# A change to a kernel

A Trainium2 kernel in raw Bass. Each change is traced through the code before it is run; then its result is given, and at the end why.

## The inputs

The reference program's inputs, by name, type and shape:

~~~text
L0_attn_x: float32 [4, 512, 256]
L0_attn_Wq: float32 [256, 256]
L0_attn_Wk: float32 [256, 256]
L0_attn_Wv: float32 [256, 256]
L0_attn_Wo: float32 [256, 256]
L0_ffn_gate_w: float32 [16, 256]
L0_ffn_expert_gate_up: float32 [16, 352, 256]
L0_ffn_expert_down: float32 [16, 256, 176]
L0_ffn_shared_gate_up: float32 [1408, 256]
L0_ffn_shared_down: float32 [256, 704]
L0_ffn_shared_gate_vec: float32 [1, 256]
~~~

## The kernel

This version passes the check below. Parts that the changes do not touch are left out, as marked.

~~~python
from contextlib import ExitStack
import concourse.bass as bass
from concourse import mybir
P = 128
B, S, D = 4, 512, 256
H, DH = 16, 16
TB = S // P
NT = B * TB
KT = D // P
E, K, I, SI = 16, 4, 176, 704
EPS = 1e-5
SLOTS = 6
SR = SLOTS * DH
MR = 3
QR = SR + MR
OCT = 8
QUAD = 4
GC = E + 1
GU = 2 * KT * P
SH = -(-SI // P)
LCOLS = KT * 2 * I + D
SCOLS = LCOLS + D
WCOLS = SCOLS + LCOLS
PAGES = (B * S * K - E) // P + E
ORDER_S = [0, B - 1, 1, 2]
XIN, YOUT, STORE_LAG = 4, 4, 8
NEG = -1e30
ALU = mybir.AluOpType
ACT = mybir.ActivationFunctionType
AX = mybir.AxisListType
F32 = mybir.dt.float32
F32R = mybir.dt.float32r
BF16 = mybir.dt.bfloat16
Q_HI, Q_MID, Q_LOW = slice(0, 3), slice(3, 6, 2), 4
K_HI, K_MID, K_LOW = slice(2, 5), slice(0, 6, 5), 1
SLOT_HI, SLOT_MID = 2, 5
MAXU = [(0, 0, 8, 4), (1, 0, 4, 2), (1, 4, 4, 2)] + [(i, h, 2, 1) for i in (2, 3) for h in range(0, OCT, 2)]
SCU = [(0, 0, 2), (0, 2, 2), (1, 0, 2), (1, 2, 2), (2, 0, 4), (3, 0, 4)]
SC_LAST = [1, 3, 4, 5]
A_USERS = {"max": "D", "mturn": "A", "score": "A", "norm": "D", "turn1": "AD"}
P_USERS = {"turn": "AD", "qk": "D", "v": "A", "stack": "A"}
M_USERS = {"wo": "A", "turn2": "AD", "logit": "A", "lturn": "D"}
P_KINDS = {"xn", "turn", "qk", "v", "rot", "high", "split", "stack"}
M_KINDS = {"wo", "stat", "add", "xn2", "turn2", "logit", "lturn"}
def users_of(item):
    if item[0] == "stack" and item[2] == 3:
        return "D"
    return A_USERS.get(item[0]) or M_USERS.get(item[0]) or P_USERS.get(item[0], "")
def apart(eng):
    eng.nop(nofuse=True)
ORDER = [
    ("xn", 0), ("max", 0, 0), ("max", 0, 1), ("max", 0, 2), ("max", 0, 3), ("max", 0, 4), ("max", 0, 5), ("xn", 1),
    ("max", 0, 6), ("max", 0, 7), ("turn", 0), ("max", 0, 8), ("max", 0, 9), ("qk", 0), ("max", 0, 10), ("turn", 1),
    ("msplit", 0), ("wo",), ("max", 1, 0), ("xn", 2), ("qk", 1), ("xn", 3), ("mturn", 0), ("rot", 0), ("max", 1, 1),
    ("high", 0), ("vmove",), ("rot", 1), ("max", 1, 2), ("v", 0), ("high", 1), ("max", 1, 3), ("split", 0),
    ("turn", 2), ("score", 0, 0), ("score", 0, 1), ("stat",), ("v", 1), ("score", 0, 2), ("turn", 3),
    ("score", 0, 3), ("qk", 2), ("max", 1, 4), ("pv", 0, 0), ("stack", 0, 0), ("max", 1, 5), ("stack", 0, 1),
    ("score", 0, 4), ("pv", 0, 1), ("split", 1), ("score", 0, 5), ("v", 2), ("score", 1, 0), ("score", 1, 1),
    ("add",), ("pv", 0, 2), ("stack", 0, 2), ("score", 1, 2), ("pv", 0, 3), ("score", 1, 3), ("copy", 0),
    ("pv", 1, 0), ("rot", 2), ("stack", 0, 3), ("stack", 1, 0), ("score", 1, 4), ("max", 1, 6), ("max", 1, 7),
    ("high", 2), ("stack", 1, 1), ("max", 1, 8), ("max", 1, 9), ("pv", 1, 1), ("max", 1, 10), ("msplit", 1),
    ("stack", 1, 2), ("xn2",), ("score", 1, 5), ("qk", 3), ("pv", 1, 2), ("rot", 3), ("mturn", 1), ("pv", 1, 3),
    ("norm", 0), ("copy", 1), ("turn2",), ("v", 3), ("split", 2), ("stack", 1, 3), ("high", 3), ("score", 2, 0),
    ("logit",), ("score", 2, 1), ("score", 2, 2), ("stack", 2, 0), ("score", 2, 3), ("pv", 2, 0), ("score", 2, 4),
    ("split", 3), ("stack", 2, 1), ("norm", 1), ("pv", 2, 1), ("score", 2, 5), ("score", 3, 0), ("score", 3, 1),
    ("pv", 2, 2), ("pv", 2, 3), ("score", 3, 2), ("score", 3, 3), ("stack", 2, 2), ("pv", 3, 0), ("score", 3, 4),
    ("score", 3, 5), ("stack", 2, 3), ("copy", 2), ("pv", 3, 1), ("turn1", 0), ("stack", 3, 0), ("pv", 3, 2),
    ("pv", 3, 3), ("norm", 2), ("copy", 3), ("stack", 3, 1), ("norm", 3), ("stack", 3, 2), ("stack", 3, 3),
    ("lturn",), ("turn1", 1),
]
AP_ORDER = [
    ("xn", 0), ("xn", 1), ("max", 0, 0), ("max", 0, 1), ("max", 0, 2), ("max", 0, 3), ("max", 0, 4), ("max", 0, 5),
    ("turn", 0), ("max", 0, 6), ("max", 0, 7), ("vmove",), ("max", 0, 8), ("max", 0, 9), ("max", 0, 10),
    ("msplit", 0), ("turn", 1), ("qk", 0), ("rot", 0), ("mturn", 0), ("max", 1, 0), ("max", 1, 1), ("max", 1, 2),
    ("qk", 1), ("high", 0), ("xn", 2), ("score", 0, 0), ("max", 1, 3), ("v", 0), ("score", 0, 1), ("rot", 1),
    ("v", 1), ("score", 0, 2), ("split", 0), ("max", 1, 4), ("turn", 2), ("pv", 0, 0), ("max", 1, 5), ("max", 1, 6),
    ("high", 1), ("qk", 2), ("score", 0, 3), ("xn", 3), ("score", 0, 4), ("stack", 0, 0), ("rot", 2), ("max", 1, 7),
    ("turn", 3), ("score", 0, 5), ("pv", 0, 1), ("stack", 0, 1), ("score", 1, 0), ("split", 1), ("stack", 0, 2),
    ("max", 1, 8), ("pv", 0, 2), ("pv", 0, 3), ("score", 1, 1), ("stack", 0, 3), ("high", 2), ("max", 1, 9),
    ("max", 1, 10), ("msplit", 1), ("stack", 1, 0), ("score", 1, 2), ("pv", 1, 0), ("stack", 1, 1), ("v", 2),
    ("mturn", 1), ("score", 1, 3), ("stack", 1, 2), ("score", 1, 4), ("qk", 3), ("score", 1, 5), ("copy", 0),
    ("pv", 1, 1), ("score", 2, 0), ("rot", 3), ("score", 2, 1), ("pv", 1, 2), ("split", 2), ("stack", 1, 3),
    ("score", 2, 2), ("pv", 1, 3), ("score", 2, 3), ("norm", 0), ("copy", 1), ("pv", 2, 0), ("high", 3), ("norm", 1),
    ("score", 2, 4), ("stack", 2, 0), ("score", 2, 5), ("pv", 2, 1), ("score", 3, 0), ("pv", 2, 2), ("score", 3, 1),
    ("score", 3, 2), ("pv", 2, 3), ("split", 3), ("stack", 2, 1), ("score", 3, 3), ("pv", 3, 0), ("score", 3, 4),
    ("stack", 2, 2), ("copy", 2), ("score", 3, 5), ("pv", 3, 1), ("stack", 2, 3), ("turn1", 0), ("pv", 3, 2),
    ("stack", 3, 0), ("norm", 2), ("pv", 3, 3), ("copy", 3), ("stack", 3, 1), ("stack", 3, 2), ("norm", 3),
    ("stack", 3, 3), ("turn1", 1), ("v", 3),
]
P_ORDER = [
    ("xn", 0), ("xn", 1), ("turn", 0), ("xn", 2), ("turn", 1), ("qk", 0), ("v", 0), ("rot", 0), ("turn", 2),
    ("xn", 3), ("high", 0), ("qk", 1), ("v", 1), ("rot", 1), ("v", 2), ("split", 0), ("turn", 3), ("high", 1),
    ("qk", 2), ("rot", 2), ("split", 1), ("stack", 0, 0), ("stack", 0, 1), ("stack", 0, 2), ("stack", 0, 3),
    ("qk", 3), ("high", 2), ("rot", 3), ("stack", 1, 0), ("stack", 1, 1), ("stack", 1, 2), ("split", 2),
# ... lines 95 to 97 left out
AM_ORDER = [
# ... lines 99 to 111 left out
class Segment:
    def __init__(self, items, start):
# ... lines 114 to 116 left out
        for item in items:
# ... lines 118 to 125 left out
            self.upto[item] = dict(n)
            self.order[ring].append(item)
        self.total = n
    def at(self, kind, item):
        return self.start[kind] + self.upto[item][kind]
    def after(self):
        return {k: self.start[k] + self.total[k] for k in self.total}
FREE = {"a": 0, "aA": 1, "aD": 1, "p": 0, "pA": 0, "pD": 0}
A_RING, P_RING = 2, 2
def segments():
    start, out = FREE, []
    for items in [P_ORDER, AP_ORDER] + [ORDER] * (B - 2) + [AM_ORDER]:
        seg = Segment(items, start)
        assert seg.total["a"] % A_RING == 0 and seg.total["p"] % P_RING == 0
        start = seg.after()
        out.append(seg)
    return out
def attention_block(nc, t, x_in, wqkv_in, wo_in, gw_in, rope_in):
    with ExitStack() as ctx:
        def sb(name, shape, dt=F32):
            return ctx.enter_context(nc.sbuf_tensor(name, shape, dt))
        def sem(name):
            return ctx.enter_context(nc.semaphore(name))
        a_ps = ctx.enter_context(nc.psum_tensor("a_ps", [P, A_RING, 2, 512], F32))
        a16 = a_ps[:].rearrange("p r b n -> p r (b n)").bitcast(BF16)
        p_ps = ctx.enter_context(nc.psum_tensor("p_ps", [P, P_RING, 512], F32))
        p16 = p_ps[:].bitcast(BF16)
        att_ps = ctx.enter_context(nc.psum_tensor("att_ps", [P, 2, 512], F32))
# ... lines 154 to 162 left out
        QT = sb("QT", [P, 2, H, S], BF16)
        KTt = sb("KTt", [P, 2, H, S], BF16)
        V = sb("V", [P, TB, H, 2 * DH])
# ... lines 166 to 236 left out
        def unit(seg, item):
            ring, n = seg.index[item]
            return (seg.start[ring] + n) % (A_RING if ring == "a" else P_RING)
        def wait_unit(eng, seg, item):
            ring = seg.index[item][0]
            eng.wait_ge(ready[ring], seg.at(ring, item))
        def run(eng, emit):
            for n, seg in enumerate(segments()):
                a = n - 1 if n > 0 else None
                p = n if n < B else None
                m = n - 2 if n > 1 else None
                for item in seg.items:
                    emit(seg, item, a, p, m)
        def heads(ap):
            return ap.rearrange("p (h d) -> p h d", d=DH)
        def pairs(ap):
            return ap.rearrange("p (h i e) -> p h i e", i=DH // 2, e=2)
        def slots(ap):
            return ap.rearrange("p h (s d) -> p h s d", d=DH)
        def move_stack(eng, copy, sem_used, seg, item, p):
            s, c = item[1:]
            wait_unit(eng, seg, item)
            dst = (QT if c < 2 else KTt)[0:SR, p % 2, (c % 2) * OCT:(c % 2 + 1) * OCT, s * P:(s + 1) * P]
            copy(dst, p16[0:SR, unit(seg, item), :].rearrange("p (h n) -> p h n", h=OCT)).then_inc(sem_used, 1)
        @block.sync
        def _(sp):
# ... lines 263 to 271 left out
            sp.dma_start(t["xs"].rearrange("(n p) d -> p n d", p=P),
                         zeros[:].unsqueeze(1).to_broadcast([P, PAGES, D])).then_inc(t["xs_zeroed"], 16)
            def emit(seg, item, a, p, m):
                kind = item[0]
                if kind == "mturn":
                    g = item[1]
                    sp.wait_ge(a_act, seg.at("aA", item))
                    for part in range(MR):
                        sp.dma_start(QT[SR + part:SR + part + 1, a % 2, g * OCT:(g + 1) * OCT, :],
                                     nT[part * OCT:(part + 1) * OCT, :]).then_inc(nrows_in[g], 16)
# ... lines 282 to 284 left out
        def _(pool):
            def scales(n):
                c = slice(0, TB) if n == 0 else slice(TB, NT)
                pool.wait_ge(var_ready, n + 1)
                pool.tensor_scalar(rs[:, c], mv[:, c, 1], EPS, None, ALU.add).then_inc(eps_added, 1)
                pool.wait_ge(eps_added, n + 1)
                pool.tensor_tensor(rs[:, c], rs[:, c], power[:, 0:c.stop - c.start], ALU.pow).then_inc(root_ready, 1)
# ... lines 292 to 308 left out
            def emit(seg, item, a, p, m):
                kind = item[0]
                if kind == "rot":
                    s = item[1]
                    pool.wait_ge(p_dve, seg.at("pD", ("qk", s)))
                    pool.tensor_tensor(rot[:, s % 2, :], rot[:, s % 2, :], rest[:, s % 2, :],
                                       ALU.add).then_inc(roped, 1)
                    if a is None and s == TB - 1:
                        scales(1)
                elif kind == "split":
# ... lines 319 to 321 left out
                    for h, low in ((0, Q_LOW), (H, K_LOW)):
                        pool.tensor_tensor(sk[:, h:h + H, low, :], r[:, h:h + H, :], sk[:, h:h + H, SLOT_MID, :],
                                           ALU.subtract).then_inc(low_ready, 1)
                elif kind == "vmove" and a == 0:
                    before = [it[0] for it in seg.items[:seg.items.index(item)]]
                    pool.wait_ge(roped, TB + before.count("rot"))
# ... lines 328 to 346 left out
        def _(act):
# ... lines 348 to 350 left out
            def emit(seg, item, a, p, m):
# ... lines 352 to 356 left out
                elif kind == "v":
                    wait_unit(act, seg, item)
                    if item[1] == 0 and a is not None:
                        act.wait_ge(v_moved, a + 1)
                    nc.scalar.copy(Vn[:, item[1]], heads(p_ps[:, unit(seg, item), 0:D])).then_inc(p_act, 1)
                elif kind == "high":
# ... lines 363 to 367 left out
                    for h, where in ((0, Q_HI), (H, K_HI)):
                        src = r[:, h:h + H, :].unsqueeze(2).to_broadcast([P, H, 3, DH])
                        nc.scalar.copy(sk[:, h:h + H, where, :], src).then_inc(high_ready, 1)
                    if a is None and s == TB - 1:
                        act.wait_ge(mix_in_sem, 32)
                        nc.scalar.copy(wo_hi[:], ws_wo).then_inc(w_hi, 1)
                        nc.scalar.copy(gw_hi[:], ws_gw).then_inc(w_hi, 1)
                elif kind == "stack" and "A" in users_of(item):
                    move_stack(act, nc.scalar.copy, p_act, seg, item, p)
                elif kind == "vmove":
# ... lines 378 to 422 left out
        def _(dve):
            x_all = t["x"]
            dve.nop(nofuse=True).then_inc(a_dve, 1)
            def statistics(n):
                tiles = range(0, TB) if n == 0 else range(TB, NT)
                for i in tiles:
                    if i % TB == 0:
                        dve.wait_ge(x_in_sem[i // TB], 16)
                    ins = nc.vector.bn_stats(stats[:, i, :], x_all[:, i, :])
                ins.then_inc(stat_step, 1)
                dve.wait_ge(stat_step, n + 1)
                for i in tiles:
                    ins = nc.vector.bn_aggr(mv[:, i, :], stats[:, i, :])
                ins.then_inc(var_ready, 1)
            def weights_low(lo, staging, hi):
                nc.vector.tensor_tensor(lo[:], staging, hi[:].bitcast(F32), ALU.subtract).then_inc(w_lo, 1)
            statistics(0)
            dve.wait_ge(root_ready, 1)
            def moments(rows, before):
                for s in range(TB):
                    ins = nc.vector.bn_stats(mstats[:, s, :], rows[:, s, :])
                ins.then_inc(mstep, 1)
                dve.wait_ge(mstep, before + 1)
                for s in range(TB):
                    ins = nc.vector.bn_aggr(mmv[:, s, :], mstats[:, s, :])
                ins.then_inc(mvar_ready, 1)
            def emit(seg, item, a, p, m):
                kind = item[0]
                if kind == "xn":
# ... lines 452 to 454 left out
                    row = p * TB + s
                    if s == 0 and a is not None:
                        dve.wait_ge(root_ready, 2)
                    xr, mean, scale = x_all[:, row, :], mv[:, row, 0:1], rs[:, row:row + 1]
                    nc.vector.tensor_scalar(xn[:, s % 2, :], xr, mean, scale, ALU.subtract,
                                            ALU.mult).then_inc(xn_ready, 1)
                    if a is None and s == 1:
                        dve.wait_ge(w_hi, 1)
                        weights_low(wqkv_lo, ws_qkv, wqkv_hi)
# ... lines 464 to 485 left out
                elif kind == "split":
# ... lines 487 to 492 left out
                    for h, where in ((0, Q_MID), (H, K_MID)):
                        src = r[:, h:h + H, :].unsqueeze(2).to_broadcast([P, H, 2, DH])
                        nc.vector.tensor_copy(sk[:, h:h + H, where, :], src).then_inc(mid_ready, 1)
                    if a is None and s == 1:
                        statistics(1)
                    if a is None and s == 3:
                        dve.wait_ge(w_hi, 3)
                        weights_low(wo_lo, ws_wo, wo_hi)
                        weights_low(gw_lo, ws_gw, gw_hi)
                elif kind == "stack" and "D" in users_of(item):
                    move_stack(dve, nc.vector.tensor_copy, p_dve, seg, item, p)
                elif kind == "max":
# ... lines 505 to 580 left out
        def _(pe):
# ... lines 582 to 596 left out
            def emit(seg, item, a, p, m):
# ... lines 598 to 606 left out
                elif kind in ("qk", "v"):
                    s = item[1]
                    pe.wait_ge(p_act, seg.at("pA", ("turn", s)))
                    pe.wait_ge(p_dve, seg.at("pD", ("turn", s)))
                    if a is None and s == 0:
                        pe.wait_ge(w_lo, 1)
                    r = take(seg, item)
# ... lines 614 to 627 left out
                elif kind == "max":
                    g, u = item[1:]
                    if g == 0 and u == 0:
                        pe.wait_ge(p_act, seg.start["pA"])
                        pe.wait_ge(p_dve, seg.start["pD"])
# ... lines 633 to 637 left out
                    for n in range(nh):
                        h = g * OCT + h0 + n
                        o = (n % hb) * w
                        nc.tensor.matmul(a_ps[:, r, n // hb, o:o + w], QT[0:SR, a % 2, h, i * P:(i + 1) * P],
                                         KTt[0:SR, a % 2, h, 0:w], start=True, stop=False, skip_group_check=True)
                        ins = nc.tensor.matmul(a_ps[:, r, n // hb, o + w - P:o + w], ident16[:], causal[:],
                                               start=False, stop=True, skip_group_check=True)
                    ins.then_inc(a_ready, 1)
                elif kind == "mturn":
# ... lines 647 to 666 left out
                elif kind == "pv":
# ... lines 668 to 675 left out
                    for n in range(QUAD):
                        u = next(u for u, (jj, h0, nh) in enumerate(SCU) if jj == j and h0 <= n < h0 + nh)
                        o = (n - SCU[u][1]) * w
                        ins = nc.tensor.matmul(att_ps[32 * n:32 * n + 32, q % 2, j * P:S], V[:, j, q * QUAD + n, :],
# ... lines 680 to 731 left out
def products(nc, out, left, right, first, last):
    for i, (l, r) in enumerate(((0, 0), (0, 1), (1, 0))):
        ins = nc.tensor.matmul(out, left[l], right[r], start=first and i == 0, stop=last and i == 2)
    return ins
def ffn_block(nc, t, wsh_in, wex_in, cst_in, cst16_in, out):
    with ExitStack() as ctx:
        def sb(name, shape, dt=F32):
            return ctx.enter_context(nc.sbuf_tensor(name, shape, dt))
        def sem(name):
            return ctx.enter_context(nc.semaphore(name))
        def pb(name, shape):
            return ctx.enter_context(nc.psum_tensor(name, shape, F32))
# ... lines 744 to 762 left out
        ctx.enter_context(nc.sbuf_tensor("w_rest", [P, w_top - nc.sbuf_base], mybir.dt.uint8))
# ... lines 764 to 772 left out
        yout = nc.alloc_sbuf_tensor_at("yout", [P, YOUT, D], F32, offset=at + (XIN + 8) * D * 4)
        assert XIN + 8 + YOUT <= NT
        stage = sb("stage", [P, 2, SCOLS])
        yst = sb("yst", [P, 2, TB, D])
        rsilu = sb("rsilu", [P, 2, I])
        h = sb("h", [P, 2, 2 * P])
        cst = sb("cst", [P, E + 1])
        cst16 = sb("cst16", [P, 2, P], BF16)
        mstats = sb("fmstats", [P, TB, 6])
        mmv = sb("fmmv", [P, TB, 2])
        mrs = sb("fmrs", [P, TB])
        mshift = sb("fmshift", [P, TB])
        eprob = sb("eprob", [P, NT, GC])
        prob = sb("prob", [P, NT, E])
        big = sb("big", [P, 3, NT])
        top = sb("top", [P, NT, 8])
        more = sb("more", [P, NT, E])
        same = sb("same", [P, NT, E])
        count = sb("count", [P, 2, NT, E + E // 2])
        comb = sb("comb", [P, NT, GC])
        crest = sb("crest", [P, NT, GC])
        mask16 = sb("mask16", [P, NT, E], BF16)
        key = sb("key", [P, NT, E])
        idx = sb("idx", [P, NT, K], mybir.dt.uint32)
        wk = sb("wk", [P, NT, K])
        cnt = sb("cnt", [P, 2, E])
        cmp = sb("cmp", [P, E, E])
        pages = sb("pages", [P, 2, E])
        fresh = sb("fresh", [P, E])
        cum = sb("cum", [P, 2, E + E // 2])
        ends = sb("ends", [P, 2, E])
        delta = sb("delta", [P, 3, E])
        late = sb("late", [P, 3, TB, E])
        tbl = sb("tbl", [P, 4])
        tbl16 = sb("tbl16", [P, 1], BF16)
        tab = sb("tab", [1, P], mybir.dt.int32)
        stats = sb("ystats", [P, TB, 6])
        mv = sb("ymv", [P, TB, 2])
        rs = sb("yrs", [P, TB])
        shift = sb("yshift", [P, TB])
        power = sb("ypower", [P, TB])
        wo_ready = sem("wo_ready")
        mix_copied = sem("mix_copied")
        fm_step = sem("fm_step")
        fm_var = sem("fm_var")
        fm_eps = sem("fm_eps")
        fm_root = sem("fm_root")
        fm_normed = sem("fm_normed")
        x2_turned = sem("x2_turned")
        x2_hi = sem("x2_hi")
        x2_lo = sem("x2_lo")
        logT_ready = sem("logT_ready")
        logT_copied = sem("logT_copied")
        logit_turned = sem("logit_turned")
        logit_ready = sem("logit_ready")
        const_set = sem("mconst_set")
        cst_in_sem = sem("cst_in_sem")
        step_done = sem("mstep_done")
        centred = sem("centred")
        exp_ready = sem("exp_ready")
        mask_ready = sem("mask_ready")
        rank_ready = sem("rank_ready")
        rank_read = sem("rank_read")
        idx_ready = sem("idx_ready")
        tbl_ready = sem("tbl_ready")
        tab_turned = sem("tab_turned")
        tab_ready = sem("tab_ready")
        scattered = sem("scattered")
        stage_in = [sem(f"stage_in{i}") for i in range(2)]
        shi_done = sem("shi_done")
        slo_done = sem("slo_done")
        ehi_done = sem("ehi_done")
        elo_done = sem("elo_done")
        w_ready = sem("w_ready")
        gate_ready = sem("gate_ready")
        up_ready = sem("up_ready")
        silu_done = sem("silu_done")
        hid_done = sem("hid_done")
        hid_hi_done = sem("hid_hi_done")
        hid_lo_done = sem("hid_lo_done")
        down_done = sem("down_done")
        y_copied = sem("y_copied")
        ysh_stored = [sem(f"ysh_stored{i}") for i in range(2)]
        h_zeroed = sem("h_zeroed")
        xin_in = [sem(f"xin_in{i}") for i in range(XIN)]
        r_turned = sem("r_turned")
        r_xhi = sem("r_xhi")
        r_xlo = sem("r_xlo")
        r_gu = sem("r_gu")
        r_silu = sem("r_silu")
        r_h = sem("r_h")
        r_hturned = sem("r_hturned")
        r_hhi = sem("r_hhi")
        r_hlo = sem("r_hlo")
        r_down = sem("r_down")
        r_y = sem("r_y")
        y_stored = [sem(f"y_stored{i}") for i in range(YOUT)]
        total_in = sem("total_in")
        got_in = [sem(f"got_in{i}") for i in range(NT)]
        c_step = sem("c_step")
        y_var = sem("y_var")
        y_eps = sem("y_eps")
        y_root = sem("y_root")
        y_out = sem("y_out")
        out_stored = sem("out_stored")
        PARTS = (slice(0, (B - 1) * TB), last_rows)
        NSTEP = B * SH
        LATE_X = 4
        RANK0, RANK1, TABLE = 5, 12, 15
        NEXT_X = {LATE_X: 1, 9: 2, 14: 3}
        block = ctx.enter_context(nc.Block())
        @block.sync
        def _(sp):
            def load_stage(i, src, cols):
                sp.dma_start(stage[:, i % 2, 0:cols], src).then_inc(stage_in[i % 2], 16)
            load_stage(0, wsh_in[0], GU + D)
            load_stage(1, wsh_in[1], GU + D)
            sp.dma_start(cst[:], cst_in).then_inc(cst_in_sem, 16)
            sp.dma_start(cst16[:], cst16_in).then_inc(cst_in_sem, 16)
            for i in range(2, SH):
                sp.wait_ge(slo_done, i - 1)
                load_stage(i, wsh_in[i], GU + D)
            def expert(e):
                if e < 2:
                    sp.wait_ge(slo_done, SH - 1 + e)
                else:
                    sp.wait_ge(w_ready, e - 1)
                load_stage(SH + e, wex_in[e], SCOLS)
            def store_shared(i):
                sp.wait_ge(y_copied, i + 1)
                b = ORDER_S[i]
                sp.dma_start(ysh[:, b * TB:(b + 1) * TB, :], yst[:, i % 2]).then_inc(ysh_stored[i % 2], 16)
            expert(0)
            expert(1)
            for i in range(B - 1):
                store_shared(i)
            for e in range(2, early):
                expert(e)
            expert(early)
            expert(early + 1)
            store_shared(B - 1)
            sp.wait_ge(scattered, 16 * NT * K)
            sp.wait_ge(x2_turned, B)
            rest = list(range(early + 2, E))
            for p in range(PAGES):
                if p >= XIN:
                    sp.wait_ge(r_turned, p - XIN + 1)
                sp.dma_start(xin[:, p % XIN, :], xs[p * P:(p + 1) * P, :]).then_inc(xin_in[p % XIN], 16)
                if p >= XIN and rest and p % 3 == 1:
                    expert(rest.pop(0))
                q = p - STORE_LAG
                if q >= 0:
                    sp.wait_ge(r_y, q + 1)
                    sp.dma_start(ys[q * P:(q + 1) * P, :], yout[:, q % YOUT, :]).then_inc(y_stored[q % YOUT], 16)
            for q in range(PAGES - STORE_LAG, PAGES):
                sp.wait_ge(r_y, q + 1)
                sp.dma_start(ys[q * P:(q + 1) * P, :], yout[:, q % YOUT, :]).then_inc(y_stored[q % YOUT], 16)
            for i in range(2):
                sp.wait_ge(ysh_stored[i], 16 * (B // 2))
            sp.wait_ge(r_down, PAGES)
            sp.dma_start(total[:], ysh).then_inc(total_in, 16)
            for b in range(B):
                sp.wait_ge(y_out, b + 1)
                sp.dma_start(out[:, b * TB:(b + 1) * TB, :], total[:, b * TB:(b + 1) * TB, :]).then_inc(out_stored, 16)
            sp.wait_ge(out_stored, 16 * B)
        @block.gpsimd
        def _(pool):
            pool.memset(count[:], 0.0).then_inc(const_set, 1)
            pool.memset(cum[:], 0.0).then_inc(const_set, 1)
            pool.memset(power[:], -0.5).then_inc(const_set, 1)
            pool.memset(h[:], 0.0).then_inc(h_zeroed, 1)
            pool.wait_ge(const_set, 3)
            def shared_low(i):
                pool.wait_ge(shi_done, i + 1)
                pool.tensor_tensor(sw_lo[:, i, :], stage[:, i % 2, 0:GU + D], sw_hi[:, i, :].bitcast(F32),
                                   ALU.subtract).then_inc(slo_done, 1)
            def root(n, var_sem, var, eps_sem, root_sem, to):
                pool.wait_ge(var_sem, n + 1)
                pool.tensor_scalar(to[:], var, EPS, None, ALU.add).then_inc(eps_sem, 1)
                pool.wait_ge(eps_sem, n + 1)
                pool.tensor_tensor(to[:], to[:], power[:], ALU.pow).then_inc(root_sem, 1)
            shared_low(0)
            root(0, fm_var, mmv[:, :, 1], fm_eps, fm_root, mrs)
            shared_low(1)
            root(1, fm_var, mmv[:, :, 1], fm_eps, fm_root, mrs)
            for i in range(2, SH):
                shared_low(i)
            pool.wait_ge(t["xs_zeroed"], 16)
            for part in range(2):
                pool.wait_ge(idx_ready, part + 1)
                if part:
                    pool.wait_ge(fm_normed, 1)
                for i in range(PARTS[part].start, PARTS[part].stop):
                    for k in range(K):
                        pool.indirect_dma_start(
                            out=xs[:, :], out_offset=bass.IndirectOffsetOnAxis(ap=idx[:, i, k:k + 1], axis=0),
                            in_=xrow[:, i, :], in_offset=None, bounds_check=PAGES * P - 1,
                            oob_is_err=False).then_inc(scattered, 16)
            pool.wait_ge(down_done, NSTEP)
            pool.wait_ge(scattered, 16 * NT * K)
            pool.wait_ge(w_ready, early)
            for e in range(early, E):
                if e > early:
                    pool.wait_ge(w_ready, e)
                n = SH + e
                s = E - 1 - e
                pool.wait_ge(stage_in[n % 2], 16 * (n // 2 + 1))
                pool.tensor_copy(w_all[:, s, 0:SCOLS], stage[:, n % 2, :]).then_inc(ehi_done, 1)
                pool.wait_ge(ehi_done, e + 1)
                pool.tensor_tensor(w_all[:, s, SCOLS:WCOLS], stage[:, n % 2, 0:LCOLS],
                                   w_all[:, s, 0:LCOLS].bitcast(F32), ALU.subtract).then_inc(elo_done, 1)
                pool.wait_ge(elo_done, e + 1 - early)
                pool.tensor_tensor(w_all[64:P, s, LCOLS:SCOLS], stage[64:P, n % 2, LCOLS:SCOLS],
                                   w_all[64:P, s, LCOLS:SCOLS].bitcast(F32), ALU.subtract).then_inc(w_ready, 1)
            for i in range(YOUT):
                pool.wait_ge(y_stored[i], 16 * len(range(i, PAGES, YOUT)))
            def gather(b):
                for i in range(b * TB, (b + 1) * TB):
                    for k in range(K):
                        pool.indirect_dma_start(
                            out=got[:, i, k, :], out_offset=None, in_=ys[:, :],
                            in_offset=bass.IndirectOffsetOnAxis(ap=idx[:, i, k:k + 1], axis=0),
                            bounds_check=PAGES * P - 1, oob_is_err=False).then_inc(got_in[i], 16)
            gather(0)
            for b in range(1, B):
                gather(b)
                root(b - 1, y_var, mv[:, :, 1], y_eps, y_root, rs)
            root(B - 1, y_var, mv[:, :, 1], y_eps, y_root, rs)
        @block.scalar
        def _(act):
            def exponentials(part):
                o = PARTS[part]
                act.wait_ge(centred, part + 1)
                nc.scalar.activation(eprob[:, o, E:GC], logit[:, o, E:GC], ACT.Exp, scale=-1.0).then_inc(exp_ready, 1)
                nc.scalar.activation(eprob[:, o, 0:E], eprob[:, o, 0:E], ACT.Exp).then_inc(exp_ready, 1)
            def shared_high(i):
                act.wait_ge(stage_in[i % 2], 16 * (i // 2 + 1))
                nc.scalar.copy(sw_hi[:, i, :], stage[:, i % 2, 0:GU + D]).then_inc(shi_done, 1)
            def expert_high(e):
                n = SH + e
                act.wait_ge(stage_in[n % 2], 16 * (n // 2 + 1))
                nc.scalar.copy(w_all[:, E - 1 - e, 0:SCOLS], stage[:, n % 2, :]).then_inc(ehi_done, 1)
            def x2_high(i):
                act.wait_ge(x2_turned, i + 1)
                if i >= 2:
                    act.wait_ge(up_ready, (i - 1) * SH)
                nc.scalar.copy(x2T_hi[:, i % 2], m_ps[:]).then_inc(x2_hi, 1)
            act.wait_ge(wo_ready, 1)
            nc.scalar.copy(mix[:], y_ps[:]).then_inc(mix_copied, 1)
            x2_high(0)
            shared_high(0)
            exponentials(0)
            shared_high(1)
            def activate(n):
                act.wait_ge(gate_ready, n + 1)
                nc.scalar.activation(silu[:, n % 2, :], gate_ps[:, n % 2, :], ACT.Silu).then_inc(silu_done, 1)
            activate(0)
            for n in range(NSTEP):
                act.wait_ge(hid_done, n + 1)
                nc.scalar.copy(hid_hi[:, n % 2, :], hid[:, n % 2, :]).then_inc(hid_hi_done, 1)
                if n in NEXT_X:
                    x2_high(NEXT_X[n])
                if n + 1 < NSTEP:
                    activate(n + 1)
                if n + 2 < SH:
                    shared_high(n + 2)
                if n == LATE_X:
# ... lines 1040 to 1049 left out
                if n >= NSTEP - early:
                    expert_high(n - (NSTEP - early))
            for p in range(-2, PAGES + 2):
                if 0 <= p < PAGES:
                    act.wait_ge(r_gu, p + 1)
                    if p >= 2:
                        act.wait_ge(r_h, p - 1)
                    nc.scalar.activation(rsilu[:, p % 2, :], gate_ps[:, p % 2, 0:I], ACT.Silu).then_inc(r_silu, 1)
                q = p + 2
                if q < PAGES:
                    act.wait_ge(r_turned, q + 1)
                    if q >= 2:
# ... lines 1062 to 1064 left out
                q = p - 1
                if 0 <= q < PAGES:
                    act.wait_ge(r_hturned, q + 1)
                    if q >= 2:
# ... lines 1069 to 1071 left out
                q = p - 2
                if 0 <= q < PAGES:
                    act.wait_ge(r_down, q + 1)
                    if q >= YOUT:
# ... lines 1076 to 1078 left out
        def _(dve):
            links = 0
            def link(ins):
                nonlocal links
                links += 1
                ins.then_inc(step_done, 1)
                dve.wait_ge(step_done, links)
# ... lines 1086 to 1089 left out
                def over(ap):
                    return ap.unsqueeze(2).to_broadcast(wide)
# ... lines 1092 to 1125 left out
                def over(ap):
                    return ap.unsqueeze(2).to_broadcast(wide)
# ... lines 1128 to 1136 left out
            def filled(part):
                cn = cnt[:, part, :].unsqueeze(2).to_broadcast([P, E, E])
                marks = cst[:, 0:E].unsqueeze(1).to_broadcast([P, E, E])
                dve.wait_ge(cst_in_sem, 32)
                link(nc.vector.tensor_tensor(cmp[:], cn, marks, ALU.is_gt))
                link(nc.vector.tensor_reduce(pages[:, part, :], cmp[:], AX.X, ALU.add))
            def running(part):
                for i in range(4):
                    old, new = cum[:, i % 2, :], cum[:, 1 - i % 2, :]
                    link(nc.vector.tensor_tensor(new[:, z:], old[:, z:], old[:, z - 2 ** i:z + E - 2 ** i], ALU.add))
            def chosen_slots(part):
                o = PARTS[part]
                for i in range(o.start, o.stop):
                    ins = nc.vector.max(top[:, i, :], key[:, i, :])
                link(ins)
                nc.vector.tensor_scalar(idx[:, o, :], top[:, o, 0:K], -1.0, None, ALU.add).then_inc(idx_ready, 1)
# ... lines 1153 to 1172 left out
            def last_slots():
                o = PARTS[1]
                flat = [P, TB, E]
                def each(ap):
                    return ap.unsqueeze(1).to_broadcast(flat)
# ... lines 1178 to 1199 left out
                yield
            def table():
                before = cmp[:, 0:2, :]
                flat = cmp[:].rearrange("p a b -> p (a b)")[:, 0:2 * E]
# ... lines 1204 to 1206 left out
                link(nc.vector.scalar_tensor_tensor(out=tbl[:, 1:2], in0=before[:, 0, E - 1:E], scalar=-float(E),
                                                    in1=tbl[:, 0:1], op0=ALU.mult, op1=ALU.add))
                link(nc.vector.tensor_scalar(tbl[:, 2:3], tbl[:, 1:2], float(E - 1), None, ALU.min))
                nc.vector.tensor_scalar(tbl16[:], tbl[:, 2:3], 1.0, None, ALU.add).then_inc(tbl_ready, 1)
                yield
                dve.wait_ge(tab_turned, 1)
                nc.vector.tensor_copy(tab[:], m_ps[0:1, 0, 0:P]).then_inc(tab_ready, 1)
                yield
            def after_attention():
                def moments(rows, n):
                    for s in range(TB):
                        ins = nc.vector.bn_stats(mstats[:, s, :], rows[:, s, :])
                    ins.then_inc(fm_step, 1)
                    dve.wait_ge(fm_step, n)
                    for s in range(TB):
                        ins = nc.vector.bn_aggr(mmv[:, s, :], mstats[:, s, :])
                    ins.then_inc(fm_var, 1)
# ... lines 1224 to 1250 left out
            def x2_low(i):
                dve.wait_ge(x2_hi, i + 1)
                nc.vector.tensor_tensor(x2T_lo[:, i % 2], m_ps[:], x2T_hi[:, i % 2].bitcast(F32),
                                        ALU.subtract).then_inc(x2_lo, 1)
            def expert_low(e):
                n = SH + e
                s = E - 1 - e
                dve.wait_ge(ehi_done, e + 1)
                nc.vector.tensor_tensor(w_all[:, s, SCOLS:WCOLS], stage[:, n % 2, 0:LCOLS],
                                        w_all[:, s, 0:LCOLS].bitcast(F32), ALU.subtract)
                nc.vector.tensor_tensor(w_all[64:P, s, LCOLS:SCOLS], stage[64:P, n % 2, LCOLS:SCOLS],
                                        w_all[64:P, s, LCOLS:SCOLS].bitcast(F32), ALU.subtract).then_inc(w_ready, 1)
            def hidden(n):
                dve.wait_ge(silu_done, n + 1)
                dve.wait_ge(up_ready, n + 1)
                nc.vector.tensor_tensor(hid[:, n % 2, :], silu[:, n % 2, :], up_ps[:, n % 2, :],
                                        ALU.mult).then_inc(hid_done, 1)
            mixing, routing, routing_last = after_attention(), route(0), route(1)
            slots0, slots1, tabling = first_slots(), last_slots(), table()
            next(routing)
            x2_low(0)
# ... lines 1272 to 1278 left out
            for n in range(NSTEP):
# ... lines 1280 to 1293 left out
                if n >= NSTEP - early:
                    expert_low(n - (NSTEP - early))
            for p in range(-2, PAGES + 1):
                if 0 <= p < PAGES:
                    dve.wait_ge(r_silu, p + 1)
                    if p >= 2:
# ... lines 1300 to 1305 left out
                q = p + 2
                if q < PAGES:
                    dve.wait_ge(r_xhi, q + 1)
                    nc.vector.tensor_tensor(xT_lo[:, q % 2], m_ps[:, q % 2, 0:D].rearrange("p (k n) -> p k n", k=KT),
                                            xT_hi[:, q % 2].bitcast(F32), ALU.subtract).then_inc(r_xlo, 1)
                q = p - 1
                if 0 <= q < PAGES:
                    dve.wait_ge(r_hhi, q + 1)
                    nc.vector.tensor_tensor(hT_lo[:, q % 2], up_ps[:, q % 2, 0:D].rearrange("p (k n) -> p k n", k=2),
# ... lines 1315 to 1354 left out
        def _(pe):
# ... lines 1356 to 1361 left out
            def turn_x2(i):
                b = ORDER_S[i]
                for s in range(TB):
                    for k in range(KT):
                        ins = nc.tensor.transpose(m_ps[:, k, s * P:(s + 1) * P],
                                                  xrow[:, b * TB + s, k * P:(k + 1) * P], ident[:])
                ins.then_inc(x2_turned, 1)
            turn_x2(0)
            def gate_up(n):
                i, j = n // SH, n % SH
                if j == 0:
                    pe.wait_ge(x2_lo, i + 1)
                if i == 0:
                    pe.wait_ge(slo_done, j + 1)
                for half, ps in ((0, gate_ps), (1, up_ps)):
                    for c in range(KT):
                        cols = slice((half * KT + c) * P, (half * KT + c + 1) * P)
                        ins = products(nc, ps[:, n % 2, :], (sw_hi[:, j, cols], sw_lo[:, j, cols]),
                                       (x2T_hi[:, i % 2, c, :], x2T_lo[:, i % 2, c, :]), c == 0, c == KT - 1)
                    ins.then_inc(up_ready if half else gate_ready, 1)
            def ranks(part):
# ... lines 1383 to 1385 left out
                pe.wait_ge(cst_in_sem, 32)
                to = m_ps[:, part, 0:(n + 1) * E]
                nc.tensor.matmul(to[:, 0:n * E], cst16[:, 0, :], mask16[:, o, :].rearrange("p n e -> p (n e)"),
                                 start=True, stop=False, skip_group_check=True)
                for i in range(n):
                    ins = nc.tensor.matmul(to[:, (i + 1) * E:(n + 1) * E].rearrange("p (n e) -> p n e", e=E),
                                           cst16[:, 1, :],
                                           mask16[:, o.start + i, :].unsqueeze(1).to_broadcast([P, n - i, E]),
                                           start=False, stop=i == n - 1, skip_group_check=True)
                ins.then_inc(rank_ready, 1)
            gate_up(0)
            for n in range(NSTEP):
                i, j = n // SH, n % SH
                if n in NEXT_X:
                    if n == LATE_X:
                        pe.wait_ge(fm_normed, 1)
                        pe.wait_ge(x2_lo, 1)
                    else:
                        pe.wait_ge(rank_read, 1)
                        pe.wait_ge(x2_lo, NEXT_X[n])
                        if n > RANK1:
                            pe.wait_ge(rank_read, 2)
                    turn_x2(NEXT_X[n])
                if n + 1 < NSTEP:
                    gate_up(n + 1)
                if n == LATE_X:
                    pe.wait_ge(x2_lo, 2)
                    for c in range(KT):
                        ins = products(nc, m_ps[:, 0, :], (t["gw_hi"][:, c, :], t["gw_lo"][:, c, :]),
                                       (x2T_hi[:, 1, c, :], x2T_lo[:, 1, c, :]), c == 0, c == KT - 1)
                    ins.then_inc(logT_ready, 1)
                if n == RANK0:
                    pe.wait_ge(logT_copied, 1)
                    for s in range(TB):
                        ins = nc.tensor.transpose(m_ps[:, 1, s * P:(s + 1) * P], logT[:, s * P:(s + 1) * P], ident[:])
                    ins.then_inc(logit_turned, 1)
                    ranks(0)
                if n == RANK1:
                    pe.wait_ge(logit_ready, 1)
                    pe.wait_ge(x2_lo, 3)
                    ranks(1)
                if n == TABLE:
                    pe.wait_ge(tbl_ready, 1)
                    pe.wait_ge(x2_lo, 4)
                    nc.tensor.matmul(m_ps[0:1, 0, 0:P], tbl16[:], ident16[:], start=True, stop=True).then_inc(tab_turned, 1)
                pe.wait_ge(hid_lo_done, n + 1)
                if j == 0:
                    if i == 0:
                        pe.wait_ge(mix_copied, 1)
                    else:
                        pe.wait_ge(y_copied, i)
                for s in range(TB):
                    cols = slice(s * P, (s + 1) * P)
                    for m, (l, r) in enumerate(((hid_hi, sw_hi), (hid_hi, sw_lo), (hid_lo, sw_hi))):
                        ins = nc.tensor.matmul(y_ps[:, s, :], l[:, n % 2, cols], r[:, j, GU:GU + D],
                                               start=(j == 0 and m == 0 and s % 2 == 0), stop=(j == SH - 1 and m == 2),
                                               skip_group_check=True)
                ins.then_inc(down_done, 1)
            pe.wait_ge(tab_ready, 1)
            needed = []
            def turn_in(p):
                pe.wait_ge(xin_in[p % XIN], 16 * (p // XIN + 1))
                if p >= 2:
                    pe.wait_ge(r_xlo, p - 1)
                for k in range(KT):
                    ins = nc.tensor.transpose(m_ps[:, p % 2, k * P:(k + 1) * P], xin[:, p % XIN, k * P:(k + 1) * P],
                                              ident[:])
                ins.then_inc(r_turned, 1)
            def weights(p, a, n):
                return w_all[:, bass.ds(E - needed[p], 1), a:a + n].rearrange("p o n -> p (o n)")
            turn_in(0)
            turn_in(1)
            for p in range(PAGES + 2):
                if p % 8 == 0:
                    for q in range(p, min(p + 8, PAGES)):
                        needed.append(pe.value_load(tab[0:1, q:q + 1], min_val=1, max_val=E))
                if p < PAGES:
                    pe.wait_ge(r_xlo, p + 1)
                    if p >= 2:
                        pe.wait_ge(r_h, p - 1)
                    pe.wait_ge(w_ready, needed[p])
                    for k in range(KT):
                        for m, (l, part) in enumerate(((xT_hi, 0), (xT_hi, 1), (xT_lo, 0))):
                            ins = nc.tensor.matmul(gate_ps[:, p % 2, 0:2 * I], l[:, p % 2, k, :],
                                                   weights(p, part * SCOLS + k * 2 * I, 2 * I),
                                                   start=k == 0 and m == 0, stop=k == KT - 1 and m == 2)
                    ins.then_inc(r_gu, 1)
                if p + 2 < PAGES:
                    turn_in(p + 2)
                q = p - 1
                if 0 <= q < PAGES:
                    pe.wait_ge(r_h, q + 1)
                    if q >= 2:
                        pe.wait_ge(r_hlo, q - 1)
                    nc.tensor.transpose(up_ps[:, q % 2, 0:P], h[:, q % 2, 0:P], ident[:])
                    nc.tensor.transpose(up_ps[:, q % 2, P:2 * P], h[:, q % 2, P:2 * P], ident[:]).then_inc(r_hturned, 1)
                q = p - 2
                if 0 <= q < PAGES:
                    pe.wait_ge(r_hlo, q + 1)
                    if q >= 2:
                        pe.wait_ge(r_y, q - 1)
                    else:
                        pe.wait_ge(y_copied, B)
                    to = y_ps[:, q % 2 * 2, :]
                    for m, (l, k, a) in enumerate(((hT_hi, 0, 2 * KT * I), (hT_hi, 0, SCOLS + 2 * KT * I),
                                                   (hT_lo, 0, 2 * KT * I), (hT_hi, 1, LCOLS), (hT_lo, 1, LCOLS))):
                        ins = nc.tensor.matmul(to, l[:, q % 2, k, :], weights(q, a, D), start=m == 0, stop=m == 4)
                    ins.then_inc(r_down, 1)
def build(nc, x, wqkv, wo, gw, rope, wsh, wex, cst, cst16, out):
    with ExitStack() as ctx:
        def sb(name, shape, dt=F32):
            return ctx.enter_context(nc.sbuf_tensor(name, shape, dt))
        t = {"x": sb("x_all", [P, NT, D]), "ident": sb("ident", [P, P]), "ident16": sb("ident16", [P, P], BF16),
             "logit": sb("logit", [P, NT, GC]), "row_base": nc.sbuf_base, "xrow": sb("xrow", [P, NT, D]),
             "w_base": nc.sbuf_base}
        for name, cols in (("attT", S), ("wo", D), ("gw", P)):
            for part in ("_hi", "_lo"):
                t[name + part] = sb(name + part, [P, KT, cols], F32R)
        for name, shape in (("xs", (PAGES * P, D)), ("ys", (PAGES * P, D)), ("ysh", (P, NT, D))):
            t[name] = nc.dram_tensor(name + "_dram", shape, F32, kind="Internal").ap()
        t["xs_zeroed"] = ctx.enter_context(nc.semaphore("xs_zeroed"))
        attention_block(nc, t, x, wqkv, wo, gw, rope)
        ffn_block(nc, t, wsh, wex, cst, cst16, out)
def kernel(L0_attn_x, L0_attn_Wq, L0_attn_Wk, L0_attn_Wv, L0_attn_Wo, L0_ffn_gate_w, L0_ffn_expert_gate_up,
           L0_ffn_expert_down, L0_ffn_shared_gate_up, L0_ffn_shared_down, L0_ffn_shared_gate_vec):
    import numpy as np
    import concourse.bacc as bacc
    from concourse.bass_utils import run_bass_kernel_spmd
    def tiles_of_rows(a, n):
        return np.ascontiguousarray(a.reshape(n, P, -1).transpose(1, 0, 2))
    x = tiles_of_rows(np.asarray(L0_attn_x).reshape(B * S, D), NT)
    wqkv = tiles_of_rows(np.concatenate([np.asarray(L0_attn_Wq).T, np.asarray(L0_attn_Wk).T,
                                         np.asarray(L0_attn_Wv).T], axis=1), KT)
    wo = tiles_of_rows(np.asarray(L0_attn_Wo).T, KT)
    gw = np.zeros((D, P), np.float32)
    gw[:, 0:E] = np.asarray(L0_ffn_gate_w).T
    gw[:, E:GC] = np.asarray(L0_ffn_shared_gate_vec).T
    gw = tiles_of_rows(gw, KT)
    inv = np.float32(10000.0) ** (-np.arange(0, DH, 2, dtype=np.float32) / np.float32(DH))
    angle = np.arange(S, dtype=np.float32)[:, None] * inv[None, :]
    cos = np.repeat(np.cos(angle), 2, axis=1)
    sin = np.repeat(np.sin(angle), 2, axis=1)
    sin[:, 0::2] = -sin[:, 0::2]
# ... lines 1529 to 1532 left out
    for part in range(2):
        rows = np.concatenate([sg[part], fill])
        wsh.append(rows.reshape(SH, P, KT, P).transpose(0, 3, 2, 1).reshape(SH, P, KT * P))
    wsh.append(np.concatenate([np.asarray(L0_ffn_shared_down).T, fill]).reshape(SH, P, D))
    wsh = np.ascontiguousarray(np.concatenate(wsh, axis=2))
    gate_up = np.asarray(L0_ffn_expert_gate_up).transpose(0, 2, 1)
# ... lines 1539 to 1549 left out
    cst16 = np.ascontiguousarray(cst16).astype(np.dtype("bfloat16"))
    nc = bacc.Bacc("TRN2", target_bir_lowering=False, num_devices=1)
    arrays, args = {}, {}
    for name, a in (("x", x), ("wqkv", wqkv), ("wo", wo), ("gw", gw), ("rope", rope), ("wsh", wsh), ("wex", wex),
                    ("cst", cst), ("cst16", cst16)):
        arrays[f"in_{name}_dram"] = a
        args[name] = nc.dram_tensor(f"in_{name}_dram", a.shape, mybir.dt.from_np(a.dtype), kind="ExternalInput").ap()
    out = nc.dram_tensor("out_dram", (P, NT, D), F32, kind="ExternalOutput").ap()
# ... lines 1558 to 1562 left out
~~~

## The check

Each version is built for the chip and then run in the instruction-level simulator with its race detector on. The run must end, and the outputs must be finite and agree with the reference within bounds. A version can fail by a data race, a semaphore race, a deadlock, NaN or inf, wrong values, a read of memory that it has not written, or a refusal by the build. The simulator fills memory that was never written with NaN and refuses most reads of bytes that still belong to an earlier tile.

## Change 1, to the kernel above

~~~diff
--- before.py
+++ after.py
@@ -24,6 +24,7 @@
 PAGES = (B * S * K - E) // P + E
 ORDER_S = [0, B - 1, 1, 2]
 XIN, YOUT, STORE_LAG = 4, 4, 8
+PACE = 2
 NEG = -1e30
 ALU = mybir.AluOpType
 ACT = mybir.ActivationFunctionType
@@ -964,6 +965,8 @@
                     pool.wait_ge(fm_normed, 1)
                 for i in range(PARTS[part].start, PARTS[part].stop):
                     for k in range(K):
+                        if i * K + k >= PACE:
+                            pool.wait_ge(scattered, 16 * (i * K + k + 1 - PACE))
                         pool.indirect_dma_start(
                             out=xs[:, :], out_offset=bass.IndirectOffsetOnAxis(ap=idx[:, i, k:k + 1], axis=0),
                             in_=xrow[:, i, :], in_offset=None, bounds_check=PAGES * P - 1,
@@ -1456,9 +1459,10 @@
             turn_in(0)
             turn_in(1)
             for p in range(PAGES + 2):
-                if p % 8 == 0:
-                    for q in range(p, min(p + 8, PAGES)):
-                        needed.append(pe.value_load(tab[0:1, q:q + 1], min_val=1, max_val=E))
+                if p % 8 == 0 and p < PAGES:
+                    needed.extend(nc.values_load_multi_w_load_instructions(
+                        tab[0:1, p:min(p + 8, PAGES)], engines=[mybir.EngineType.PE], min_val=1, max_val=E,
+                        skip_runtime_bounds_check_because="VectorE has bounded the table to 1..E")[1])
                 if p < PAGES:
                     pe.wait_ge(r_xlo, p + 1)
                     if p >= 2:
~~~

### Trace

1. The diff, in order:
   - Hunk 1 adds `PACE = 2`, a Python constant.
   - Hunk 2 adds, in the GpSimd scatter loop, a wait on `scattered` before each `indirect_dma_start` into `xs`, from flat index 2 on.
   - Hunk 3 replaces the PE's per-entry `pe.value_load(tab[0:1, q:q + 1], ...)` by one call over `tab[0:1, p:min(p + 8, PAGES)]` whose element `[1]` extends `needed`, and adds `p < PAGES` to the guard.

2. Hunk 1: the name `PACE` is set at module level beside `XIN, YOUT, STORE_LAG = 4, 4, 8`. Its only use is in hunk 2, and no printed line rebinds it. Nothing on the chip changes from this line alone.

3. Hunk 2, counts. Write n = i*K + k, with K = 4. Part 0 is `slice(0, (B - 1) * TB)`, so i = 0..11 and n = 0..47. Part 1 is `last_rows`, whose definition is left out; the closing `16 * NT * K` = 1024 requires four more tiles, and i = 12..15 gives n = 48..63. With that, n DMAs have been issued before the wait of trip n.
   - n = 0, 1: no wait.
   - n = 2: wait for 16 * 1 = 16; issued so far 32.
   - n = 30: wait for 464; issued 480.
   - n = 48: wait for 752; issued 768.
   - n = 63: wait for 992; issued 1008.

4. Can the new wait hang? The target is 16(n - 1) and 16n has been issued ahead of it on the same engine. A scatter depends on no later Pool instruction, so the value is always reached. The later waits for 1024 on `pool` and `sp` are unaltered. No cycle comes from pacing.

5. Which increments meet the wait at n = 2? Scatters 0 and 1 have both been started, each with `.then_inc(scattered, 16)`, and nothing waited between them. The value 16 can come from scatter 0 alone, from scatter 1 alone, or from partial counts such as 10 of one and 6 of the other. The Trainium skill's DMA page says each engine's last descriptor posts its own +1, that nothing orders DMAs across the 16 engines, and that two DMAs in flight sharing one semaphore let a wait pass before the earlier one has landed; it asks for one semaphore per in-flight slot.

6. Does issue order on the one Pool queue settle it? No: that ordering does not make completion first-in, first-out. At n = 3 the target is 32 with 48 issued. The wait at n = 2 guaranteed only a sum of 16, so scatters 0, 1 and 2 may all still be open. The ambiguity persists to n = 63. It would vanish if the target equalled everything issued, 16n, which in this formula is PACE = 1.

7. How do the surrounding waits compare? `xin_in[p % XIN]`, `stage_in[i % 2]` and `y_stored[q % YOUT]` are split by slot, and `got_in[i]` is split by tile. `cst_in_sem` waits for 32, both loads. The old uses of `scattered` wait only for the total. The new wait is a partial target over open DMAs, with no second wait that identifies which one finished.

8. Is data endangered by it? The scatter reads `idx` and `xrow` and writes `xs`. The wait frees no buffer, and the readers of `xs` still wait for 1024 through `sp.wait_ge(scattered, 16 * NT * K)`. Values should therefore stay right; the exposure is the semaphore itself.

9. Hunk 3. PAGES = 8176 // 128 + 16 = 79. The loop has p = 0..80. At p = 0 the slice is 0:8; at p = 40, 40:48; at p = 72, 72:79, seven entries. At p = 80 the old inner range was empty, and the new guard skips an empty slice. `needed` ends at 79 entries if `[1]` is the list of values, one per element. The builder's return shape cannot be checked from printed lines.

10. Is `tab` written before the load? `pe.wait_ge(tab_ready, 1)` stands before the loop and stays; DVE's `tensor_copy(tab[:], ...)` increments it. The bounds rest on `ALU.min` with E - 1 and then adding 1; the lower side is partly in left-out `table` lines. The consumers `weights` and `pe.wait_ge(w_ready, needed[p])` are unaltered. No removed wait goes with the old block.

11. Weighing: the load hunk shows no fault in printed lines, leaving only the builder helper's behaviour open. The pacing wait is ambiguous from its first trip, n = 2, on every schedule that reaches it, ahead of the table load. A detector that checks whether different increments can meet a wait should stop there. The remaining doubt is whether it treats one Pool queue's completions as ordered. Forecast: a semaphore race on `scattered`.

Verdict before the run: it fails with a semaphore race (chance of passing: 17 in 100).

### Result

The version failed with a semaphore race.

~~~text
SemaphoreRace: Pool (I-4909) waits for semaphore $169 scattered >= 16, which can be met by Pool (I-4903) (incremented it to 16) and also by Pool (I-4906) (incremented it to 32): on hardware the wait may pass after either.
~~~

## Trying a fix

Step 5 found this fault: the Pool wait I-4909 is the one at n = 2, and I-4903 and I-4906 are scatters 0 and 1, either able to supply the 16. Waiting for everything issued, after each batch of `PACE` scatters, removes the choice without another semaphore.

~~~diff
--- before.py
+++ after.py
@@ -966,6 +966,6 @@
                 for i in range(PARTS[part].start, PARTS[part].stop):
                     for k in range(K):
-                        if i * K + k >= PACE:
-                            pool.wait_ge(scattered, 16 * (i * K + k + 1 - PACE))
+                        if i * K + k > 0 and (i * K + k) % PACE == 0:
+                            pool.wait_ge(scattered, 16 * (i * K + k))
                         pool.indirect_dma_start(
                             out=xs[:, :], out_offset=bass.IndirectOffsetOnAxis(ap=idx[:, i, k:k + 1], axis=0),
~~~

At n = 2, 4, ..., 62 the target 16n equals all increments issued, so every counted scatter is needed and every later one is ordered after the wait. At most two scatters stay open, and the total of 1024 is unchanged. No hang follows, since each target has been issued. The remaining doubt is the PE load helper: its returned values and bounds, which the first failure may have hidden. Chance of passing: 85 in 100.

The patched version ran through, but was refused by a rule of the check.

~~~text
loaded_wait: it waits on a semaphore against a value that is loaded from memory and that nothing bounds; a chip waits for ever on a negative one: load it with value_load(min_val=, max_val=), which asserts them, or wait against max(value, 0): ['PE_tmp_load_tab_10166', 'PE_tmp_load_tab_10167', 'PE_tmp_load_tab_10168', 'PE_tmp_load_tab_10169', 'PE_tmp_load_tab_10170', 'PE_tmp_load_tab_10171', 'PE_tmp_load_tab_10172', 'PE_tmp_load_tab_10173',
~~~

### A second try, on top of the first

The first try held: the run completed without a semaphore race, and a second fault now shows. The cut list names PE registers loaded from `tab`. They enter `needed` eight at a time, 79 in all, and `pe.wait_ge(w_ready, needed[p])` waits against each. The change passes `min_val=1, max_val=E` but also `skip_runtime_bounds_check_because`, which likely turns those limits into a claim that nothing asserts. The old `value_load` had the same limits and no skip. The reason given, that VectorE bounded the table, is invisible to the wait, and the printed `ALU.min` gives only the upper side. A repair must assert the bounds. Dropping the skip does so at the one load, guards `weights` also, and keeps the batched load that a return to `value_load` would lose.

~~~diff
--- before.py
+++ after.py
@@ -1462,6 +1462,5 @@
                 if p % 8 == 0 and p < PAGES:
                     needed.extend(nc.values_load_multi_w_load_instructions(
-                        tab[0:1, p:min(p + 8, PAGES)], engines=[mybir.EngineType.PE], min_val=1, max_val=E,
-                        skip_runtime_bounds_check_because="VectorE has bounded the table to 1..E")[1])
+                        tab[0:1, p:min(p + 8, PAGES)], engines=[mybir.EngineType.PE], min_val=1, max_val=E)[1])
                 if p < PAGES:
                     pe.wait_ge(r_xlo, p + 1)
~~~

Without the skip the helper should assert 1 to E on each of the 79 values before a wait on `w_ready` uses one, as `value_load` did. The kernel passed with those same limits, so the values satisfy them. No count, buffer or semaphore changes. The open points are whether the skip argument may be omitted and whether the helper's assertion is recognised as that of `value_load` is; both are likely. Chance of passing: 77 in 100.

The patched version passed the check.

The run confirms that the paced scatters and the batched load pass together; it was not run on a chip. The two patches together cure both faults, but the first adds more order than needed: scatter 2 now waits for scatters 0 and 1, so the sliding overlap of two becomes pairs. "Eight at a time" is not exact: the call at p = 72 brings seven. "A repair must assert the bounds" is too strict: the message also allows a wait against `max(value, 0)`. How the helper asserts is not printed; the pass shows only that the check now finds the values bounded.

## Why change 1 failed

Among DMAs that share one semaphore, an increment that a wait did not count is safe only when it is ordered after the wait or after the increments counted; Scatter 1, issued beside scatter 0 before the wait, has neither. Before, `scattered` was waited on only for its total. A wait against a value loaded from memory needs a bound on it, asserted at the load or made by waiting against `max(value, 0)`; `value_load` with its limits gave the first. On a chip an early pass frees no buffer: `xs` is read only after the total of 1024.

The trace in hindsight. The forecast was right, by the reported cause, and step 5 decided it. Step 11's doubt about the Pool queue's order is settled as step 6 had it: the checker does not count those completions as ordered. Step 8's finding that data stay right holds in the code. Step 11 was wrong that the load hunk shows no fault: step 10 rested the bounds on arithmetic in `table`, and missed that the new skip argument left the loaded values without an asserted bound, with nothing in its place. The helper's return shape, left open in step 9, served as expected. Step 3's reading of the left-out `last_rows`, on which the counts of the first fix rest too, was not contradicted.

To carry over. When a pacing wait is added over DMAs that share one semaphore, check whether its target is less than everything issued so far; if so, different DMAs can meet it unless those that it does not count are ordered after those that it counts. A target equal to all that was issued, or one semaphore per in-flight slot, removes the choice. When a load is replaced, check that a value used in a wait is still bounded, by limits asserted at the load or by a wait against `max(value, 0)`.
